# Gated cross-attention followed by a routed top-two expert feed-forward layer

A Trainium2 kernel in raw Bass, and a series of changes to it. Each change is traced through the code, then its result is given.

The kernel runs five engine blocks in raw form and orders them by semaphores whose counts grow with the sequence or tile number. In the first phase each of NB = 16 sequences gets one `body` on every engine: normalisation, query, key and value projections, the first two with three-part bf16 splits made on Pool, softmax attention, a gated residual, a second normalisation and router logits, with the tail of sequence n - 1 run inside the body of sequence n. Meanwhile SP, Pool and ACT split the expert weights into high and low fp16 parts in `wall`; the pieces in `LATE` follow after the loop through two stage buffers. DVE and PE then rank the tokens, and DVE writes the slot lists `slot_token` and `slot_dest`, from sums made on PE, and `tile_expert`. The second phase walks NT tiles: Pool gathers rows, PE, ACT and DVE run the two-layer expert in double buffers, Pool scatters the results to `y_d`, and SP reads them back for the gated sum.

## The inputs

The reference program's inputs, by name, type and shape:

~~~text
x: float32 [16, 256, 256]
ctx_1024: float32 [16, 256, 256]
g_xattn: float32 [1]
g_ffn: float32 [1]
L0_xattn_Wq: float32 [256, 256]
L0_xattn_bq: float32 [256]
L0_xattn_Wk: float32 [256, 256]
L0_xattn_bk: float32 [256]
L0_xattn_Wv: float32 [256, 256]
L0_xattn_bv: float32 [256]
L0_xattn_Wo: float32 [256, 256]
L0_xattn_bo: float32 [256]
L0_ffn_Wr: float32 [256, 8]
L0_ffn_br: float32 [8]
L0_ffn_W1: float32 [8, 256, 1024]
L0_ffn_b1: float32 [8, 1024]
L0_ffn_W2: float32 [8, 1024, 256]
L0_ffn_b2: float32 [8, 256]
~~~

## The kernel

This version passes the check below. Parts that the changes do not touch are left out, as marked.

~~~python
from contextlib import ExitStack
import concourse.bass as bass
from concourse import mybir
ALU = mybir.AluOpType
ACT = mybir.ActivationFunctionType
AX = mybir.AxisListType
F32 = mybir.dt.float32
F16 = mybir.dt.float16
BF16 = mybir.dt.bfloat16
I32 = mybir.dt.int32
ds = bass.ds
P = 128
EPS = 1e-5
WSCALE = 256.0
HSCALE = 16.0
Q_TERM = [0, 0, 1, 1, 0, 2]
K_TERM = [0, 1, 0, 1, 2, 0]
NTERM = len(Q_TERM)
def flamingo(nc, x, ctx_in, g_xattn, g_ffn, Wq, bq, Wk, bk, Wv, bv, Wo, bo, Wr, br, W1, b1, W2, b2, out):
    NB, L, D = x.shape
    E, _, H = W1.shape
    NH, DH = 16, D // 16
    C = L // P
    M = D // P
    HC = H // P
    T = NB * L
    NI = T // P
    NT = (2 * T + E * (P - 1)) // P
    KR = NTERM * DH
    BIG = 3.0e38
# ... lines 31 to 33 left out
    with ctx:
        def sem(name):
            return ctx.enter_context(nc.semaphore(name))
        def dram(name, shape, dt):
            return nc.dram_tensor(name, shape, dt, kind="Internal").ap()
        cursor = [-(-nc.sbuf_base // 64) * 64]
        def sb(name, shape, dt, at=None):
            size = 1
            for s in shape[1:]:
                size *= s
            size *= 2 if dt in (F16, BF16) else 4
            size = -(-size // 32) * 32
            where = cursor if at is None else at
            t = nc.alloc_sbuf_tensor_at(name, shape, dt, offset=where[0])
            where[0] += size
            return t
        part_d = {s: [dram(f"{s}_parts{i}", (3, D, L), BF16) for i in range(2)] for s in "qk"}
        x1_d = dram("x1_rows", (T, D), F32)
        xn2_d = dram("xn2_rows", (T, D), F32)
        y_d = dram("y_rows", (2 * T + NT * P, D), F32)
        ident = sb("ident", [P, P], F32)
        tri = sb("tri", [P, P], BF16)
        ones = sb("ones", [P, P], BF16)
        logits = sb("logits", [P, NI, E], F32)
        b1_col = sb("b1_col", [P, E * HC], F32)
        gate1 = sb("gate1", [P, NI], F32)
# ... lines 60 to 65 left out
        W_KEPT = 6
# ... lines 67 to 69 left out
        A = over
# ... lines 71 to 112 left out
        R = late
        b2_b = sb("b2_b", [P, E, D], F32, R)
        x1_all = sb("x1_all", [P, NI, D], F32, R)
        B0 = [R[0]]
        iota_e = sb("iota_e", [P, E], F32, B0)
        iota_b = sb("iota_b", [P, P], F32, B0)
        unused_row = sb("unused_row", [P, NT], F32, B0)
        tok_val = sb("tok_val", [P, NI], F32, B0)
        tok_neg = sb("tok_neg", [P, NI], F32, B0)
        t3 = sb("t3", [P, NI, E], F32, B0)
        oh1 = sb("oh1", [P, NI, E], F32, B0)
        oh2 = sb("oh2", [P, NI, E], F32, B0)
        picked = sb("picked", [P, NI, E], BF16, B0)
# ... lines 126 to 144 left out
        NHOT = 16
# ... lines 146 to 148 left out
        tsum = sb("tsum", [P, NT], F32, B0)
        tflag = sb("tflag", [P, NT], F32, B0)
        tfull = sb("tfull", [P, NT], F32, B0)
        te3 = sb("te3", [1, NT, E], F32, B0)
        wst_late = sb("wst_late", [P, M * H // 2], F32, B0)
        assert B0[0] <= wst_at, (B0[0], wst_at)
        C0 = [R[0]]
        gather_idx = [sb(f"gather_idx{i}", [P, 1], I32, C0) for i in range(2)]
        dest_idx = [sb(f"dest_idx{i}", [P, 1], I32, C0) for i in range(2)]
        xg = [sb(f"xg{i}", [P, D], F32, C0) for i in range(2)]
        xh = [sb(f"xh{i}", [P, M, P], F16, C0) for i in range(2)]
        xl = [sb(f"xl{i}", [P, M, P], F16, C0) for i in range(2)]
        hid = [sb(f"hid{i}", [P, H], F32, C0) for i in range(2)]
        hh = [sb(f"hh{i}", [P, H], F16, C0) for i in range(2)]
        hl = [sb(f"hl{i}", [P, H], F16, C0) for i in range(2)]
        yb = [sb(f"yb{i}", [P, D], F32, C0) for i in range(2)]
        assert C0[0] <= nc.sbuf_usable_end, C0[0]
        D0 = [R[0]]
        DT = 4
# ... lines 168 to 170 left out
        banks = ctx.enter_context(nc.psum_tensor("banks", [P, 8, 512], F32))
        def bank(i):
            return banks[:, i, :]
# ... lines 174 to 213 left out
        b2_full, x1_full = sem("b2_full"), sem("x1_full")
        iota_ready = sem("iota_ready")
        diff_ready, gexp_ready = sem("diff_ready"), sem("gexp_ready")
        picked_ready, rank_done = sem("picked_ready"), sem("rank_done")
        hot_ready, hot_used, lists_ready = sem("hot_ready"), sem("hot_used"), sem("lists_ready")
        idx_ready, dest_ready = sem("idx_ready"), sem("dest_ready")
        xg_full = [sem(f"xg_full{i}") for i in range(2)]
        gT_done, xh_ready, xl_ready = sem("gT_done"), sem("xh_ready"), sem("xl_ready")
        h_done, hid_ready, hh_ready, hl_ready = sem("h_done"), sem("hid_ready"), sem("hh_ready"), sem("hl_ready")
        y_done, y_ready = sem("y_done"), sem("y_ready")
        y_sent = [sem(f"y_sent{i}") for i in range(2)]
        y_back = [sem(f"y_back{i}") for i in range(2)]
        out_ready = sem("out_ready")
        out_sent = [sem(f"out_sent{i}") for i in range(2)]
        N_CONST = 11
        HOLDS = (nc.sync.engine, nc.gpsimd.engine)
        def hold(eng, s, v):
            eng.wait_ge(s, v)
            if not isinstance(v, int):
                eng.sem_inc(passed, 1)
        def wait(eng, s, v):
            if isinstance(v, int) and v <= 0:
                return
            hold(eng, s, v) if eng.engine in HOLDS else eng.wait_ge(s, v)
        def bodies(eng, body):
            body(0, 0, False, True)
            body(0, 1, False, True)
            with eng.Fori(1, NB // 2 - 1) as t:
                body(t, 0, True, True)
                body(t, 1, True, True)
            body(NB // 2 - 1, 0, False, True)
            body(NB // 2 - 1, 1, False, False)
        assert NB // 2 - 2 == W_KEPT
        def weight_at(e, w, part, a, b):
            return wall[:, ds(e, 1), w, part, a:b].rearrange("p e n -> p (e n)")
        LATE = [(e, w, half) for e in range(W_KEPT, E) for w in range(2) for half in range(2)]
        HALF = M * H // 2
        def weight_rows(e, w, half):
            if w == 0:
                return W1[e, half * P:(half + 1) * P, :]
            return W2[e, half * H // 2:(half + 1) * H // 2, :].rearrange("(c p) n -> p c n", p=P)
        def stage_view(buf, w):
            return buf[:, :] if w == 0 else buf[:, :].rearrange("p (c n) -> p c n", n=D)
# ... lines 257 to 259 left out
        def _(sp):
            def load_x(n, t, par):
                wait(sp, xn_ready, 2 * (n - 1))
                sp.dma_start(xin[par][:], x_rows[n]).then_inc(xin_full[par], 16)
                wait(sp, ctxT_done, n - 1)
                sp.dma_start(cin[par][:], ctx_rows[n]).then_inc(cin_full[par], 16)
            def parts(n, t, par):
                for name, src, cut_, dst_stored, full in (("k", kparts, k_split, k_stored, ks_full), ("q", qparts, q_split, q_stored, qs_full)):
                    wait(sp, full, 16 * NTERM * (n - 1))
                    hold(sp, cut_, n + 1)
                    sp.dma_start(part_d[name][par].rearrange("s (m p) t -> p s m t", p=P), src[:]).then_inc(dst_stored, 16)
                wait(sp, st_done, 8 * (n - 1))
                for name, terms, stored, dst, full in (("k", K_TERM, k_stored, ks, ks_full), ("q", Q_TERM, q_stored, qs, qs_full)):
                    hold(sp, stored, 16 * (n + 1))
                    for i, s in enumerate(terms):
                        sp.dma_start(dst[par][DH * i:DH * (i + 1), :, :],
                                     part_d[name][par][s].rearrange("(h d) t -> d h t", d=DH)).then_inc(full, 16)
            def results(n):
                hold(sp, x1_ready, 2 * (n + 1))
                sp.dma_start(x1_d[ds(n * L, L), :].rearrange("(c p) d -> p c d", p=P), x1b[:]).then_inc(x1_stored, 16)
                hold(sp, xn2_ready, 2 * (n + 1))
                sp.dma_start(xn2_d[ds(n * L, L), :].rearrange("(c p) d -> p c d", p=P), xn2b[:]).then_inc(xn2_stored, 16)
            def residual(n):
                wait(sp, x1_ready, 2 * n)
                sp.dma_start(xres[:], x_rows[n]).then_inc(xres_full, 16)
            sp.dma_start(xin[0][:], x_rows[0]).then_inc(xin_full[0], 16)
            sp.dma_start(cin[0][:], ctx_rows[0]).then_inc(cin_full[0], 16)
# ... lines 287 to 295 left out
            def body(t, par, weights, nxt):
                n = 2 * t + par
                static = isinstance(n, int)
                if not static or n + 2 < NB:
                    load_x(n + 2, t + 1, par)
                if weights:
                    e = t - 1
                    i = 2 * (t - 1) + par
                    for w in range(2):
                        wait(sp, w_lo, 2 * i + w)
                        if w == 0:
                            src = W1[ds(e, 1), par * P:(par + 1) * P, :].rearrange("e p n -> p (e n)")
                        else:
                            src = W2[ds(e, 1), par * H // 2:(par + 1) * H // 2, :].rearrange("e (c p) n -> p (e c) n", p=P)
                        sp.dma_start(stage_view(wst[0], w), src).then_inc(w_full, 16)
                        if w == 0 and (not static or n > 0):
                            residual(n - 1)
                elif n > 0:
                    residual(n - 1)
                for s in range(2):
                    hold(sp, nm_evac, 2 * n + s + 1)
                    sp.dma_start(qs[par][KR:KR + 1, 8 * s:8 * s + 8, :], negmax_row[s][:]).then_inc(row_full[s], 16)
                if not static or n > 0:
                    results(n - 1)
                if nxt:
                    parts(n + 1, t + par, 1 - par)
            bodies(sp, body)
            hold(sp, k_stored, 16 * NB)
            hold(sp, q_stored, 16 * NB)
            hold(sp, v_done, NB)
            residual(NB - 1)
            for i, (e, w, half) in enumerate(LATE):
                if i == 0:
                    wait(sp, w_lo, 4 * W_KEPT)
                if i == 1:
                    results(NB - 1)
                    hold(sp, lg_evac, NB)
                    hold(sp, x1_stored, 16 * NB)
                    hold(sp, xn2_stored, 16 * NB)
                    sp.dma_start(b2_b[:].rearrange("p e d -> p (e d)"), b2.rearrange("e d -> (e d)").partition_broadcast(P)).then_inc(b2_full, 16)
                if i >= 2:
                    hold(sp, late_lo, i - 1)
                sp.dma_start(stage_view(late_stage[i % 2], w), weight_rows(e, w, half)).then_inc(late_full[i % 2], 16)
            sp.dma_start(x1_all[:], x1_d.rearrange("(i p) d -> p i d", p=P)).then_inc(x1_full, 16)
            hold(sp, y_sent[0], 16 * ((NT + 1) // 2))
            hold(sp, y_sent[1], 16 * (NT // 2))
            for i in range(NI // DT):
                if i >= 2:
                    hold(sp, out_sent[i % 2], 16 * (i // 2))
                sp.dma_start(y1b[i % 2][:], y_d[i * DT * P:(i + 1) * DT * P, :].rearrange("(i p) d -> p i d", p=P)).then_inc(y_back[i % 2], 16)
                sp.dma_start(y2b[i % 2][:], y_d[T + i * DT * P:T + (i + 1) * DT * P, :].rearrange("(i p) d -> p i d", p=P)).then_inc(y_back[i % 2], 16)
            for s in range(2):
                hold(sp, out_sent[s], 16 * (NI // DT // 2))
        @block.gpsimd
        def _(pool):
            chain = [0, 0]
            def link(ins):
                chain[0] += 1
                ins.then_inc(pool_chain, 1)
                hold(pool, pool_chain, chain[0] + chain[1])
# ... lines 356 to 367 left out
            nc.gpsimd.affine_select(out=tri[:], in_=tri[:], compare_op=ALU.is_gt, fill=0.0, base=0,
                                    pattern=[[1, P]], channel_multiplier=-1).then_inc(pool_ready, 1)
            def cut(src, dst):
                link(nc.gpsimd.tensor_copy(dst[:, 0], src[:]))
                link(nc.gpsimd.tensor_tensor(rest[:], src[:], dst[:, 0], ALU.subtract))
                link(nc.gpsimd.tensor_copy(dst[:, 1], rest[:]))
                return nc.gpsimd.tensor_tensor(dst[:, 2], rest[:], dst[:, 1], ALU.subtract)
            def inverse_root(n, which):
                hold(pool, var_ready[which], n + 1)
                nc.gpsimd.tensor_tensor(rstd[which][:], var_eps[which][:], minus_half[:], ALU.pow).then_inc(rstd_ready[which], 1)
            def cut_k(n):
                hold(pool, k_evac, n + 1)
                wait(pool, k_stored, 16 * n)
                wait(pool, q_split, n)
                cut(yk, kparts).then_inc(k_split, 1)
            def cut_q(n):
                hold(pool, q_evac, n + 1)
                wait(pool, q_stored, 16 * n)
                hold(pool, k_split, n + 1)
                cut(yq, qparts).then_inc(q_split, 1)
            def residual(n):
                hold(pool, xres_full, 16 * (n + 1))
                if isinstance(n, int) and n == 0:
                    hold(pool, obias_ready, 1)
                nc.gpsimd.tensor_tensor(xres[:], xres[:], out_bias[:].unsqueeze(1).broadcast_to([P, C, D]),
                                        ALU.add).then_inc(xb_ready, 1)
            hold(pool, pool_ready, 1)
            inverse_root(0, 0)
            cut_k(0)
            cut_q(0)
            def body(t, par, weights, nxt):
                n = 2 * t + par
                post = not isinstance(n, int) or n > 0
                if nxt:
                    inverse_root(n + 1, 0)
                if weights:
                    i = 2 * (t - 1) + par
                    hold(pool, w_full, 16 * (2 * i + 1))
                    nc.gpsimd.tensor_scalar(wst[0][:], wst[0][:], WSCALE, None, ALU.mult).then_inc(w_scaled, 1)
                if post:
                    residual(n - 1)
                if weights:
                    hold(pool, w_hi, 2 * i + 1)
                    nc.gpsimd.tensor_tensor(weight_at(t - 1, 0, 1, par * HALF, (par + 1) * HALF), wst[0][:],
                                            weight_at(t - 1, 0, 0, par * HALF, (par + 1) * HALF), ALU.subtract).then_inc(w_lo, 1)
                if nxt:
                    cut_k(n + 1)
                if post:
                    inverse_root(n - 1, 1)
                if nxt:
                    cut_q(n + 1)
                if weights:
                    hold(pool, w_full, 16 * (2 * i + 2))
                    nc.gpsimd.tensor_scalar(wst[0][:], wst[0][:], WSCALE, None, ALU.mult).then_inc(w_scaled, 1)
                    hold(pool, w_hi, 2 * i + 2)
                    nc.gpsimd.tensor_tensor(weight_at(t - 1, 1, 1, par * HALF, (par + 1) * HALF), wst[0][:],
                                            weight_at(t - 1, 1, 0, par * HALF, (par + 1) * HALF), ALU.subtract).then_inc(w_lo, 1)
            PER_BODY = 6
# ... lines 426 to 430 left out
                body(t, 0, True, True)
                body(t, 1, True, True)
                assert chain[0] == was + 2 * PER_BODY
            chain[0], chain[1] = was + (NB // 2 - 2) * 2 * PER_BODY, 0
            body(NB // 2 - 1, 0, False, True)
            body(NB // 2 - 1, 1, False, False)
            def late_scale(i):
                hold(pool, late_full[i % 2], 16 * (i // 2 + 1))
                nc.gpsimd.tensor_scalar(late_stage[i % 2][:], late_stage[i % 2][:], WSCALE, None, ALU.mult).then_inc(late_scaled, 1)
            def late_low(i):
                e, w, half = LATE[i]
                hold(pool, late_hi, i + 1)
                nc.gpsimd.tensor_tensor(wall[:, e, w, 1, half * HALF:(half + 1) * HALF], late_stage[i % 2][:],
                                        wall[:, e, w, 0, half * HALF:(half + 1) * HALF], ALU.subtract).then_inc(late_lo, 1)
            late_scale(0)
            residual(NB - 1)
            inverse_root(NB - 1, 1)
            hold(pool, lg_evac, NB)
            hold(pool, x1_stored, 16 * NB)
            hold(pool, xn2_stored, 16 * NB)
            nc.gpsimd.iota(iota_e[:], [[1, E]], base=-E, channel_multiplier=0, allow_small_or_imprecise_dtypes=True)
            nc.gpsimd.iota(iota_b[:], [[1, P]], base=0, channel_multiplier=0, allow_small_or_imprecise_dtypes=True)
            nc.gpsimd.iota(unused_row[:], [[P, NT]], base=2 * T - T // 2, channel_multiplier=1, allow_small_or_imprecise_dtypes=True)
            nc.gpsimd.memset(onesf[:], 1.0)
            nc.gpsimd.iota(tok_val[:], [[P, NI]], base=-T // 2, channel_multiplier=1,
                           allow_small_or_imprecise_dtypes=True).then_inc(iota_ready, 1)
            for i in range(len(LATE)):
                if i + 1 < len(LATE):
                    late_scale(i + 1)
                late_low(i)
            hold(pool, lists_ready, 3)
            def gather(j, half, par):
                wait(pool, xg_full[par], 16 * half)
                nc.gpsimd.tensor_copy(gather_idx[par][:], slot_token[:, ds(j, 1)]).then_inc(idx_ready, 1)
                hold(pool, idx_ready, j + 1)
                wait(pool, gT_done, j - 1)
                nc.gpsimd.indirect_dma_start(xg[par][:], None, xn2_d,
                                             bass.IndirectOffsetOnAxis(gather_idx[par][:, 0:1], 0)).then_inc(xg_full[par], 16)
            def scatter(j, half, par):
                wait(pool, y_sent[par], 16 * half)
                nc.gpsimd.tensor_copy(dest_idx[par][:], slot_dest[:, ds(j, 1)]).then_inc(dest_ready, 1)
                hold(pool, dest_ready, j + 1)
                hold(pool, y_ready, j + 1)
                nc.gpsimd.indirect_dma_start(y_d, bass.IndirectOffsetOnAxis(dest_idx[par][:, 0:1], 0),
                                             yb[par][:], None).then_inc(y_sent[par], 16)
            gather(0, 0, 0)
            gather(1, 0, 1)
# ... lines 478 to 490 left out
        def _(act):
# ... lines 492 to 504 left out
            def norm_T(n):
                act.wait_ge(xT_done, n + 1)
                wait(act, q_done, n)
                nc.scalar.activation(xnT[:].rearrange("p m t -> p (m t)"), bank(2), ACT.Copy).then_inc(xT_evac, 1)
            def context_T(n):
                act.wait_ge(ctxT_done, n + 1)
                wait(act, v_done, n)
                nc.scalar.activation(ctxT[:].rearrange("p m t -> p (m t)"), bank(3), ACT.Copy).then_inc(ctxT_evac, 1)
            def biased(n, which, src, done, split, dst, evac):
                act.wait_ge(done, n + 1)
# ... lines 515 to 519 left out
            def values(n, par):
                act.wait_ge(v_done, n + 1)
                wait(act, av_mm, 8 * (n - 1))
                for c in range(C):
# ... lines 524 to 531 left out
            def attended_T(n):
                act.wait_ge(cT_done, n + 1)
                wait(act, lg_done, n)
                nc.scalar.activation(cT[:].rearrange("p m t -> p (m t)"), bank(3), ACT.Copy).then_inc(cT_evac, 1)
            def norm2_T(n):
                act.wait_ge(x2T_done, n + 1)
                act.wait_ge(o_done, n + 1)
                nc.scalar.activation(cT[:].rearrange("p m t -> p (m t)"), bank(5), ACT.Copy).then_inc(x2T_evac, 1)
            prep(0, 0)
            def body(t, par, weights, nxt):
                n = 2 * t + par
                post = not isinstance(n, int) or n > 0
                def high(w):
                    i = 2 * (2 * (t - 1) + par) + w
                    act.wait_ge(w_scaled, i + 1)
                    nc.scalar.activation(weight_at(t - 1, w, 0, par * HALF, (par + 1) * HALF), wst[0][:], ACT.Copy).then_inc(w_hi, 1)
                if weights:
                    high(0)
                if nxt:
                    prep(n + 1, 1 - par)
                if post:
                    attended_T(n - 1)
                    norm2_T(n - 1)
                for v in range(8):
                    act.wait_ge(st_done, 8 * n + v + 1)
                    wait(act, av_mm, 8 * n + v - 1)
                    nc.scalar.activation(probs[v % 2][:].rearrange("p h t -> p (h t)"),
                                         banks[:, 2 + 2 * (v % 2):4 + 2 * (v % 2), :].rearrange("p b t -> p (b t)"),
                                         ACT.Exp, scale=float(DH) ** -0.5).then_inc(exp_done, 1)
                    if weights and v == 3:
                        high(1)
            bodies(act, body)
            def late_high(i):
                e, w, half = LATE[i]
                act.wait_ge(late_scaled, i + 1)
                nc.scalar.activation(wall[:, e, w, 0, half * HALF:(half + 1) * HALF], late_stage[i % 2][:], ACT.Copy).then_inc(late_hi, 1)
            late_high(0)
            attended_T(NB - 1)
            norm2_T(NB - 1)
            for i in range(1, 2):
                late_high(i)
            act.wait_ge(diff_ready, 1)
            nc.scalar.activation(gexp[:], gexp[:], ACT.Exp).then_inc(gexp_ready, 1)
            for i in range(2, len(LATE)):
                late_high(i)
            act.wait_ge(lists_ready, 3)
            def high_x(j, par):
                act.wait_ge(gT_done, j + 1)
                wait(act, h_done, 2 * (j - 1))
                nc.scalar.activation(xh[par][:].rearrange("p m t -> p (m t)"), banks[:, par, 0:M * P], ACT.Copy,
                                     scale=WSCALE).then_inc(xh_ready, 1)
            def relu(j, par):
                e = act.value_load(tile_expert[0:1, ds(j, 1)], min_val=0, max_val=E - 1)
                wait(act, hl_ready, j - 1)
                for half in range(2):
                    act.wait_ge(h_done, 2 * j + half + 1)
                    for i in range(HC // 2):
                        c = half * (HC // 2) + i
# ... lines 590 to 607 left out
            for i in range(NI // DT):
                act.wait_ge(out_ready, i + 1)
                act.dma_start(out.rearrange("b (c p) d -> p (b c) d", p=P)[:, i * DT:(i + 1) * DT, :], y1b[i % 2][:]).then_inc(out_sent[i % 2], 16)
        @block.vector
        def _(dve):
            chain = [0, 0]
            def link(ins):
                chain[0] += 1
                ins.then_inc(dve_chain, 1)
                dve.wait_ge(dve_chain, chain[0] + chain[1])
# ... lines 618 to 620 left out
            link(nc.vector.tensor_tensor(out_bias[:], banks[:, 6, 0:D], bo_b[:], ALU.add))
            nc.vector.tensor_scalar(out_bias[:], out_bias[:], tanh_x[:], None, ALU.mult).then_inc(obias_ready, 1)
            def variance(src, which):
                for c in range(C):
# ... lines 625 to 630 left out
                link(ins)
                nc.vector.tensor_scalar(var_eps[which][:], mean_var[which][:, :, 1], EPS, None, ALU.add).then_inc(var_ready[which], 1)
            def normalize(n, src, dst, which, ready):
                dve.wait_ge(rstd_ready[which], n + 1)
                for c in range(C):
                    nc.vector.tensor_scalar(dst[:, c, :], src[:, c, :], mean_var[which][:, c, 0:1], rstd[which][:, c:c + 1],
                                            ALU.subtract, ALU.mult).then_inc(ready, 1)
            def norm1_stats(n, t, par):
                dve.wait_ge(xin_full[par], 16 * (t + 1))
                variance(xin[par], 0)
            def norm1(n, par):
                wait(dve, xT_done, n)
                normalize(n, xin[par], xn, 0, xn_ready)
# ... lines 644 to 651 left out
            def residual(n):
                dve.wait_ge(o_done, n + 1)
                dve.wait_ge(xb_ready, n + 1)
                wait(dve, x1_stored, 16 * n)
                for c in range(C):
                    nc.vector.scalar_tensor_tensor(out=x1b[:, c, :], in0=banks[:, 4, c * D:(c + 1) * D], scalar=tanh_x[:],
                                                   in1=xres[:, c, :], op0=ALU.mult, op1=ALU.add).then_inc(x1_ready, 1)
            def norm2_stats(n):
                dve.wait_ge(x1_ready, 2 * (n + 1))
                variance(x1b, 1)
            def norm2(n):
                wait(dve, xn2_stored, 16 * n)
                wait(dve, x2T_done, n)
                normalize(n, x1b, xn2b, 1, xn2_ready)
            def router(n):
                dve.wait_ge(lg_done, n + 1)
                nc.vector.tensor_tensor(logits[:, ds(n * C, C), :], banks[:, 6, 0:C * E].rearrange("p (c e) -> p c e", e=E),
                                        br_b[:].unsqueeze(1).broadcast_to([P, C, E]), ALU.add).then_inc(lg_evac, 1)
# ... lines 670 to 682 left out
            def body(t, par, weights, nxt):
                n = 2 * t + par
                post = not isinstance(n, int) or n > 0
                if nxt:
                    norm1_stats(n + 1, t + par, 1 - par)
                for u in range(16):
                    reduce(n, u)
                    if nxt and u == 1:
                        norm1(n + 1, 1 - par)
                    if post and u in (3, 4):
                        attended(n - 1, u - 3)
                    if u == 10:
                        max_row(n, 0)
                    if post and u == 11:
                        residual(n - 1)
                        norm2_stats(n - 1)
                    if post and u == 13:
                        norm2(n - 1)
                max_row(n, 1)
                if post:
                    router(n - 1)
                for g in range(4):
                    dve.wait_ge(av_mm, 8 * n + 2 * g + 2)
                    if g == 0:
                        wait(dve, tok_done, 2 * n)
                    nc.vector.tensor_copy(oT[:, g, :], banks[:, 6 + g % 2, 0:L]).then_inc(av_evac, 1)
            PER_BODY = 2 + 2 + 2
# ... lines 710 to 728 left out
            dve.wait_ge(xn2_stored, 16 * NB)
            dve.wait_ge(x1_stored, 16 * NB)
            def over_e(a):
                return a.unsqueeze(2).broadcast_to([P, NI, E])
# ... lines 733 to 741 left out
            choose(masked, best2, oh2)
            nc.vector.tensor_tensor(picked[:], oh1[:], oh2[:], ALU.add).then_inc(picked_ready, 1)
            nc.vector.tensor_tensor(gexp[:], best2[:], best1[:], ALU.subtract).then_inc(diff_ready, 1)
            dve.wait_ge(rank_done, 1)
# ... lines 746 to 773 left out
            for n in range(2 * NI):
# ... lines 775 to 778 left out
                nc.vector.tensor_scalar(hot_col[:, n % NHOT, :], iota_b[:, 0:NT], slot_col[:, k, i:i + 1], tok_val[:, i:i + 1],
                                        ALU.is_equal, ALU.mult).then_inc(hot_ready, 1)
            dve.wait_ge(gexp_ready, 1)
            link(nc.vector.tensor_scalar(index[:], gexp[:], 1.0, None, ALU.add))
# ... lines 783 to 787 left out
            link(nc.vector.tensor_reduce(tsum[0:1, :], te3[:], AX.X, ALU.add))
            nc.vector.tensor_scalar(tile_expert[:], tsum[0:1, :], float(E - 1), None, ALU.min).then_inc(lists_ready, 1)
            dve.wait_ge(hot_used, 2 * NI)
            link(nc.vector.tensor_copy(tval[:], banks[:, 2, 0:2 * NT].rearrange("p (k j) -> p k j", k=2)))
            link(nc.vector.tensor_tensor(tsum[:], tval[:, 0, :], tval[:, 1, :], ALU.add))
            link(nc.vector.tensor_scalar(tflag[:], tsum[:], 0.0, None, ALU.is_gt))
            link(nc.vector.tensor_tensor(tfull[:], tsum[:], tflag[:], ALU.subtract))
            link(nc.vector.tensor_scalar(tfull[:], tfull[:], float(T // 2), None, ALU.add))
            nc.vector.tensor_copy(slot_token[:], tfull[:]).then_inc(lists_ready, 1)
            link(nc.vector.tensor_scalar(tflag[:], tval[:, 1, :], 0.0, float(T), ALU.not_equal, ALU.mult))
            link(nc.vector.tensor_tensor(tfull[:], tfull[:], tflag[:], ALU.add))
            link(nc.vector.scalar_tensor_tensor(out=tflag[:], in0=tsum[:], scalar=0.0, in1=unused_row[:], op0=ALU.is_equal, op1=ALU.mult))
            nc.vector.tensor_tensor(slot_dest[:], tfull[:], tflag[:], ALU.add).then_inc(lists_ready, 1)
            dve.wait_ge(lists_ready, 3)
            dve.wait_ge(b2_full, 16)
            def low_x(j, par):
                dve.wait_ge(xh_ready, j + 1)
                nc.vector.scalar_tensor_tensor(out=xl[par][:].rearrange("p m t -> p (m t)"), in0=banks[:, par, 0:M * P], scalar=WSCALE,
                                               in1=xh[par][:].rearrange("p m t -> p (m t)"), op0=ALU.mult,
                                               op1=ALU.subtract).then_inc(xl_ready, 1)
            def cut_hidden(j, par):
                dve.wait_ge(hid_ready, 2 * (j + 1))
                wait(dve, y_done, j - 1)
                nc.vector.tensor_copy(hh[par][:], hid[par][:]).then_inc(hh_ready, 1)
                dve.wait_ge(hh_ready, j + 1)
                nc.vector.tensor_tensor(hl[par][:], hid[par][:], hh[par][:], ALU.subtract).then_inc(hl_ready, 1)
            def result(j, half, par):
                e = dve.value_load(tile_expert[0:1, ds(j, 1)], min_val=0, max_val=E - 1)
                dve.wait_ge(y_done, j + 1)
                wait(dve, y_sent[par], 16 * half)
                nc.vector.scalar_tensor_tensor(out=yb[par][:], in0=banks[:, 6 + par, 0:D], scalar=1.0 / HSCALE / WSCALE,
                                               in1=b2_b[:, ds(e, 1), :].rearrange("p e d -> p (e d)"), op0=ALU.mult, op1=ALU.add).then_inc(y_ready, 1)
            low_x(0, 0)
            low_x(1, 1)
            cut_hidden(0, 0)
            for j in range(2):
                low_x(j + 2, j)
                cut_hidden(j + 1, 1 - j)
                result(j, 0, j)
            with dve.Fori(1, (NT - 3) // 2) as t:
                for par in range(2):
                    low_x(2 * t + par + 2, par)
                    cut_hidden(2 * t + par + 1, 1 - par)
                    result(2 * t + par, t, par)
            for j in range(NT - 3, NT):
                if j + 2 < NT:
                    low_x(j + 2, j % 2)
                if j + 1 < NT:
                    cut_hidden(j + 1, (j + 1) % 2)
                result(j, j // 2, j % 2)
            dve.wait_ge(x1_full, 16)
            for i in range(NI // DT):
                dve.wait_ge(y_back[i % 2], 32 * (i // 2 + 1))
                for k in range(DT):
                    n = i * DT + k
                    ins = nc.vector.scalar_tensor_tensor(out=y1b[i % 2][:, k, :], in0=y1b[i % 2][:, k, :], scalar=gate1[:, n:n + 1],
# ... lines 844 to 851 left out
        def _(pe):
            pe.wait_ge(pool_ready, 1)
            pe.wait_ge(consts, 16 * N_CONST)
            NV = E * HC + 3 * M
            nc.tensor.transpose(banks[:, 7, 0:NV], oT[0:NV, 0, 0:P], ident[0:NV, 0:NV]).then_inc(b1t_done, 1)
            pe.wait_ge(bvcol_ready, 1)
            for m in range(M):
                ins = nc.tensor.matmul(banks[:, 6, 0:D], probs[0][:, m, 0:P], wo[:, m, :], start=(m == 0), stop=(m == M - 1))
            ins.then_inc(bvwo_done, 1)
            def turn(src, dst_bank, done):
                for c in range(C):
                    for m in range(M):
                        ins = nc.tensor.transpose(banks[:, dst_bank, m * L + c * P:m * L + (c + 1) * P], src[:, c, m * P:(m + 1) * P], ident[:])
                ins.then_inc(done, 1)
# ... lines 866 to 868 left out
                if isinstance(n, int):
                    wait(pe, v_evac, n)
                turn(xn, 2, xT_done)
            def context_T(n, t, par):
                pe.wait_ge(cin_full[par], 16 * (t + 1))
                wait(pe, exp_done, 8 * (n - 2) + 7)
                if isinstance(n, int):
                    wait(pe, ctxT_evac, n)
                turn(cin[par], 3, ctxT_done)
            def project_T(n, w, src, dst_bank, done):
                for m in range(M):
                    for k in range(M):
                        ins = nc.tensor.matmul(banks[:, dst_bank, m * L:(m + 1) * L], w[:, k, m * P:(m + 1) * P], src[:, k, :],
                                               start=(k == 0), stop=(k == M - 1))
                ins.then_inc(done, 1)
            def q(n):
                pe.wait_ge(xT_evac, n + 1)
                if isinstance(n, int) and n == 0:
                    pe.wait_ge(obias_ready, 1)
                wait(pe, av_evac, 4 * (n - 2) + 3)
                if isinstance(n, int):
                    wait(pe, q_evac, n)
                project_T(n, wq, xnT, 6, q_done)
            def k(n):
                pe.wait_ge(ctxT_evac, n + 1)
                if isinstance(n, int) and n == 0:
                    pe.wait_ge(biases_ready, 2)
                wait(pe, av_evac, 4 * (n - 1))
                if isinstance(n, int):
                    wait(pe, k_evac, n)
                project_T(n, wk, ctxT, 7, k_done)
            def v(n):
                pe.wait_ge(xT_evac, n + 1)
                for c in range(C):
                    for m in range(M):
                        ins = nc.tensor.matmul(banks[:, 2, c * D:(c + 1) * D], ctxT[:, m, c * P:(c + 1) * P], wv[:, m, :],
                                               start=(m == 0), stop=(m == M - 1))
                ins.then_inc(v_done, 1)
            def scores_max(n, par, u):
                hp, c = u // 2, u % 2
# ... lines 909 to 917 left out
            def turn_max(n, s, nxt):
                pe.wait_ge(mx_red, 16 * n + 8 * (s + 1))
                if s == 0:
                    if nxt:
                        pe.wait_ge(k_evac, n + 2)
                    else:
                        pe.wait_ge(av_evac, 4 * n)
                else:
                    pe.wait_ge(nm_evac, 2 * n + 1)
                for c in range(C):
                    ins = nc.tensor.matmul(banks[0:8, 7, c * P:(c + 1) * P], negmax[:, c, 8 * s:8 * s + 8], ident[:], start=True, stop=True)
                ins.then_inc(nm_done, 1)
            def scores(n, par, v_, nxt, post):
# ... lines 931 to 937 left out
                if v_ == 1 and post:
                    pe.wait_ge(x1_ready, 2 * n)
                    pe.wait_ge(x2T_evac, n)
                if v_ >= 2:
# ... lines 942 to 947 left out
            def attend(n, par, v_, post):
                g, c = v_ // 2, v_ % 2
                pe.wait_ge(exp_done, 8 * n + v_ + 1)
                if v_ == 0:
                    pe.wait_ge(v_evac, n + 1)
                    if post:
                        pe.wait_ge(lg_evac, n)
                if v_ == 2:
                    pe.wait_ge(nm_evac, 2 * n + 2)
                if c == 0 and g >= 2:
                    pe.wait_ge(av_evac, 4 * n + g - 1)
# ... lines 959 to 968 left out
            def attended_T(n, nxt):
                pe.wait_ge(cn_ready, 2 * (n + 1))
                if nxt:
                    pe.wait_ge(ctxT_evac, n + 3)
                turn(cn, 3, cT_done)
# ... lines 974 to 980 left out
            def norm2_T(n):
                pe.wait_ge(xn2_ready, 2 * (n + 1))
                turn(xn2b, 5, x2T_done)
            def router(n, nxt):
                pe.wait_ge(x2T_evac, n + 1)
                if nxt:
                    pe.wait_ge(q_evac, n + 3)
                for c in range(C):
                    for m in range(M):
# ... lines 990 to 997 left out
            def body(t, par, weights, nxt):
                n = 2 * t + par
                post = not isinstance(n, int) or n > 0
                for u in range(16):
                    scores_max(n, par, u)
                    if nxt:
                        if u == 1:
                            context_T(n + 1, t + par, 1 - par)
                        if u == 4:
                            norm_T(n + 1)
                        if u == 5:
                            k(n + 1)
                        if u == 6:
                            q(n + 1)
                        if u == 7:
                            v(n + 1)
                    if post:
                        if u in (2, 3):
                            turn_out(n - 1, u - 2)
                        if u == 8:
                            attended_T(n - 1, nxt)
                        if u == 10:
                            output(n - 1)
                        if u == 15:
                            norm2_T(n - 1)
                    if u == 9:
                        turn_max(n, 0, nxt)
                turn_max(n, 1, nxt)
                if post:
                    router(n - 1, nxt)
                for v_ in range(8):
                    scores(n, par, v_, nxt, post)
                    if v_ >= 1:
                        attend(n, par, v_ - 1, post)
                attend(n, par, 7, post)
# ... lines 1033 to 1041 left out
            nc.tensor.matmul(banks[:, 0, 0:NI * E], tri[:], flat, start=True, stop=True)
            nc.tensor.matmul(banks[:, 1, 0:NI * E], ones[:], flat, start=True, stop=True).then_inc(rank_done, 1)
            for n in range(2 * NI):
                kk, i = n // NI, n % NI
                pe.wait_ge(hot_ready, n + 1)
                nc.tensor.matmul(banks[:, 2, kk * NT:(kk + 1) * NT], hot_row[:, n % NHOT, :], hot_col[:, n % NHOT, :],
                                 start=(i == 0), stop=(i == NI - 1)).then_inc(hot_used, 1)
            pe.wait_ge(lists_ready, 3)
            pe.wait_ge(late_lo, len(LATE))
            def gathered_T(j, half, par):
                pe.wait_ge(xg_full[par], 16 * (half + 1))
                wait(pe, xl_ready, j - 1)
                for m in range(M):
                    ins = nc.tensor.transpose(banks[:, par, m * P:(m + 1) * P], xg[par][:, m * P:(m + 1) * P], ident[:])
                ins.then_inc(gT_done, 1)
            def first(j, par):
                e = pe.value_load(tile_expert[0:1, ds(j, 1)], min_val=0, max_val=E - 1)
                pe.wait_ge(xl_ready, j + 1)
                wait(pe, hid_ready, 2 * (j - 1))
                for c in range(HC):
                    half, i = c // (HC // 2), c % (HC // 2)
                    dst = banks[:, 2 + 2 * par + half, i * P:(i + 1) * P]
                    for m in range(M):
                        a = m * H + c * P
                        hi, lo = weight_at(e, 0, 0, a, a + P), weight_at(e, 0, 1, a, a + P)
                        nc.tensor.matmul(dst, hi, xh[par][:, m, :], start=(m == 0), stop=False)
                        nc.tensor.matmul(dst, hi, xl[par][:, m, :], start=False, stop=False)
                        ins = nc.tensor.matmul(dst, lo, xh[par][:, m, :], start=False, stop=(m == M - 1))
                    if i == HC // 2 - 1:
                        ins.then_inc(h_done, 1)
# ... lines 1072 to 1100 left out
_INS = ['x', 'ctx_1024', 'g_xattn', 'g_ffn', 'L0_xattn_Wq', 'L0_xattn_bq', 'L0_xattn_Wk', 'L0_xattn_bk', 'L0_xattn_Wv',
        'L0_xattn_bv', 'L0_xattn_Wo', 'L0_xattn_bo', 'L0_ffn_Wr', 'L0_ffn_br', 'L0_ffn_W1', 'L0_ffn_b1', 'L0_ffn_W2', 'L0_ffn_b2']
def kernel(**inputs):
# ... lines 1104 to 1108 left out
    for name in _INS:
        a = np.ascontiguousarray(inputs[name])
        arrays[f"in_{name}"] = a
        args.append(nc.dram_tensor(f"in_{name}", a.shape, mybir.dt.from_np(a.dtype), kind="ExternalInput").ap())
    out = nc.dram_tensor("out_dram", inputs["x"].shape, F32, kind="ExternalOutput").ap()
# ... lines 1114 to 1117 left out
~~~

## The check

Each version is built for the chip and then run in the instruction-level simulator with its race detector on. The run must end, and the outputs must be finite and agree with the reference within bounds. A version can fail by a data race (a PSUM bank conflict among them), a semaphore race, a deadlock, NaN or inf, wrong values, a read of memory that it has not written, or a refusal by the build. The simulator fills memory that was never written with NaN and refuses most reads of bytes that still belong to an earlier tile.

## Change 1, to the kernel above

~~~diff
--- before.py
+++ after.py
@@ -50,7 +50,7 @@
         part_d = {s: [dram(f"{s}_parts{i}", (3, D, L), BF16) for i in range(2)] for s in "qk"}
         x1_d = dram("x1_rows", (T, D), F32)
         xn2_d = dram("xn2_rows", (T, D), F32)
-        y_d = dram("y_rows", (2 * T + NT * P, D), F32)
+        y_d = dram("y_rows", (2 * T + P, D), F32)
         ident = sb("ident", [P, P], F32)
         tri = sb("tri", [P, P], BF16)
         ones = sb("ones", [P, P], BF16)
@@ -116,7 +116,7 @@
         B0 = [R[0]]
         iota_e = sb("iota_e", [P, E], F32, B0)
         iota_b = sb("iota_b", [P, P], F32, B0)
-        unused_row = sb("unused_row", [P, NT], F32, B0)
+        iota_p = sb("iota_p", [P, 1], F32, B0)
         tok_val = sb("tok_val", [P, NI], F32, B0)
         tok_neg = sb("tok_neg", [P, NI], F32, B0)
         t3 = sb("t3", [P, NI, E], F32, B0)
@@ -323,11 +323,11 @@
             hold(sp, k_stored, 16 * NB)
             hold(sp, q_stored, 16 * NB)
             hold(sp, v_done, NB)
-            residual(NB - 1)
             for i, (e, w, half) in enumerate(LATE):
                 if i == 0:
                     wait(sp, w_lo, 4 * W_KEPT)
                 if i == 1:
+                    residual(NB - 1)
                     results(NB - 1)
                     hold(sp, lg_evac, NB)
                     hold(sp, x1_stored, 16 * NB)
@@ -434,6 +434,8 @@
             chain[0], chain[1] = was + (NB // 2 - 2) * 2 * PER_BODY, 0
             body(NB // 2 - 1, 0, False, True)
             body(NB // 2 - 1, 1, False, False)
+            residual(NB - 1)
+            inverse_root(NB - 1, 1)
             def late_scale(i):
                 hold(pool, late_full[i % 2], 16 * (i // 2 + 1))
                 nc.gpsimd.tensor_scalar(late_stage[i % 2][:], late_stage[i % 2][:], WSCALE, None, ALU.mult).then_inc(late_scaled, 1)
@@ -443,14 +445,12 @@
                 nc.gpsimd.tensor_tensor(wall[:, e, w, 1, half * HALF:(half + 1) * HALF], late_stage[i % 2][:],
                                         wall[:, e, w, 0, half * HALF:(half + 1) * HALF], ALU.subtract).then_inc(late_lo, 1)
             late_scale(0)
-            residual(NB - 1)
-            inverse_root(NB - 1, 1)
             hold(pool, lg_evac, NB)
             hold(pool, x1_stored, 16 * NB)
             hold(pool, xn2_stored, 16 * NB)
             nc.gpsimd.iota(iota_e[:], [[1, E]], base=-E, channel_multiplier=0, allow_small_or_imprecise_dtypes=True)
             nc.gpsimd.iota(iota_b[:], [[1, P]], base=0, channel_multiplier=0, allow_small_or_imprecise_dtypes=True)
-            nc.gpsimd.iota(unused_row[:], [[P, NT]], base=2 * T - T // 2, channel_multiplier=1, allow_small_or_imprecise_dtypes=True)
+            nc.gpsimd.iota(iota_p[:], [[0, 1]], base=0, channel_multiplier=1, allow_small_or_imprecise_dtypes=True)
             nc.gpsimd.memset(onesf[:], 1.0)
             nc.gpsimd.iota(tok_val[:], [[P, NI]], base=-T // 2, channel_multiplier=1,
                            allow_small_or_imprecise_dtypes=True).then_inc(iota_ready, 1)
@@ -458,7 +458,7 @@
                 if i + 1 < len(LATE):
                     late_scale(i + 1)
                 late_low(i)
-            hold(pool, lists_ready, 3)
+            hold(pool, lists_ready, 2)
             def gather(j, half, par):
                 wait(pool, xg_full[par], 16 * half)
                 nc.gpsimd.tensor_copy(gather_idx[par][:], slot_token[:, ds(j, 1)]).then_inc(idx_ready, 1)
@@ -568,11 +568,11 @@
             late_high(0)
             attended_T(NB - 1)
             norm2_T(NB - 1)
-            for i in range(1, 2):
+            for i in range(1, 3):
                 late_high(i)
             act.wait_ge(diff_ready, 1)
             nc.scalar.activation(gexp[:], gexp[:], ACT.Exp).then_inc(gexp_ready, 1)
-            for i in range(2, len(LATE)):
+            for i in range(3, len(LATE)):
                 late_high(i)
             act.wait_ge(lists_ready, 3)
             def high_x(j, par):
@@ -796,7 +796,8 @@
             nc.vector.tensor_copy(slot_token[:], tfull[:]).then_inc(lists_ready, 1)
             link(nc.vector.tensor_scalar(tflag[:], tval[:, 1, :], 0.0, float(T), ALU.not_equal, ALU.mult))
             link(nc.vector.tensor_tensor(tfull[:], tfull[:], tflag[:], ALU.add))
-            link(nc.vector.scalar_tensor_tensor(out=tflag[:], in0=tsum[:], scalar=0.0, in1=unused_row[:], op0=ALU.is_equal, op1=ALU.mult))
+            link(nc.vector.tensor_scalar(iota_p[:], iota_p[:], float(2 * T - T // 2), None, ALU.add))
+            link(nc.vector.tensor_scalar(tflag[:], tsum[:], 0.0, iota_p[:, 0:1], ALU.is_equal, ALU.mult))
             nc.vector.tensor_tensor(slot_dest[:], tfull[:], tflag[:], ALU.add).then_inc(lists_ready, 1)
             dve.wait_ge(lists_ready, 3)
             dve.wait_ge(b2_full, 16)
~~~

The change has unused slots share P rows of `y_d`, replaces `unused_row` with `iota_p`, lowers pool's `lists_ready` wait to 2, and moves the last `residual`, `inverse_root` and a `late_high` call. Two things are to be checked: whether SP ever reads back the rows of `y_d` that unused slots share, and whether pool can reach `late_scale(0)` without needing anything ACT issues after `late_high(0)`.

SP reads `y_d` back in slices that start at `i * DT * P` and `T + i * DT * P` and end at row 2T. For an unused slot `tsum` is 0, so `tfull` is T/2 and `tflag` is 2T - T/2 + p; the destination is row 2T + p, p below 128. The shared rows are never read, which does not order the scatters in flight that write them.

Pool now issues `inverse_root(NB - 1, 1)` ahead of `late_scale(0)`. It holds for `var_ready[1]` at 16, which DVE's `norm2_stats(15)` raises after `x1_ready` reaches 32. That needs DVE's `residual(15)`, which waits for `o_done` at 16. `o_done` marks PE's use of `cT`, since ACT's `norm2_T` waits for it before reusing `cT`. ACT fills `cT` in `attended_T(15)`, behind `late_high(0)`, which waits for `late_scaled` at 1. `late_scale(0)` is the first to raise it, behind `inverse_root` on Pool. The circle is closed.

The `lists_ready` wait of 2 is a second fault: `gather` may write `xg[0]` while DVE uses `iota_p`, and `B0` and `C0` both start at `R[0]`. The lists need the last router, so the circle comes first.

Verdict: it deadlocks.

Result: the version deadlocked.

~~~text
DeadlockException: Deadlock detected!
simulate(): machine quiescent with 43 timeline(s) still parked — deadlock:
  core 0 I-1494: parked on SemWait { wait: SyncWait { sync_type: semaphore, id: 168, ant_name: Some("late_scaled"), wait_mode: sem_ge_imm, wait_value: Some(1), wait_reg: None }, receive_overhead_ns: 8 }
  core 0 I-1496: parked on DeviceAcquire { device: Engine { engine: Activation, component: WAIT_STAGE }, role: OTHER, parts: DeviceParts { mask: 65535, mode: 0 } }
  core 0 I-2765: parked on SemWait { wait: SyncWait { sync_type: semaphore, id: 150, ant_name: Some("o_done"), wait_mode: sem_ge_imm, wait_value: Some(16), wait_reg: None }, receive_overhead_ns: 11 }
  core 0 I-4780: parked on DeviceAcquire { device: Engine { engine: PE, component: WAIT_STAGE }, role: OTHER, parts: DeviceParts { mask: 65535, mode: 0 } }
[cut]
~~~

## Change 2, to the kernel above

This one passes the check and is taken as given; a later change starts from it.

~~~diff
--- before.py
+++ after.py
@@ -152,10 +152,11 @@
         te3 = sb("te3", [1, NT, E], F32, B0)
         wst_late = sb("wst_late", [P, M * H // 2], F32, B0)
         assert B0[0] <= wst_at, (B0[0], wst_at)
+        RING = 4
         C0 = [R[0]]
-        gather_idx = [sb(f"gather_idx{i}", [P, 1], I32, C0) for i in range(2)]
+        gather_idx = [sb(f"gather_idx{i}", [P, 1], I32, C0) for i in range(RING)]
         dest_idx = [sb(f"dest_idx{i}", [P, 1], I32, C0) for i in range(2)]
-        xg = [sb(f"xg{i}", [P, D], F32, C0) for i in range(2)]
+        xg = [sb(f"xg{i}", [P, D], F32, C0) for i in range(RING)]
         xh = [sb(f"xh{i}", [P, M, P], F16, C0) for i in range(2)]
         xl = [sb(f"xl{i}", [P, M, P], F16, C0) for i in range(2)]
         hid = [sb(f"hid{i}", [P, H], F32, C0) for i in range(2)]
~~~

## Change 3, to the kernel above

~~~diff
--- before.py
+++ after.py
@@ -266,18 +266,18 @@
             def parts(n, t, par):
                 for name, src, cut_, dst_stored, full in (("k", kparts, k_split, k_stored, ks_full), ("q", qparts, q_split, q_stored, qs_full)):
                     wait(sp, full, 16 * NTERM * (n - 1))
-                    hold(sp, cut_, n + 1)
+                    sp.wait_ge(cut_, n + 1)
                     sp.dma_start(part_d[name][par].rearrange("s (m p) t -> p s m t", p=P), src[:]).then_inc(dst_stored, 16)
                 wait(sp, st_done, 8 * (n - 1))
                 for name, terms, stored, dst, full in (("k", K_TERM, k_stored, ks, ks_full), ("q", Q_TERM, q_stored, qs, qs_full)):
-                    hold(sp, stored, 16 * (n + 1))
+                    sp.wait_ge(stored, 16 * (n + 1))
                     for i, s in enumerate(terms):
                         sp.dma_start(dst[par][DH * i:DH * (i + 1), :, :],
                                      part_d[name][par][s].rearrange("(h d) t -> d h t", d=DH)).then_inc(full, 16)
             def results(n):
-                hold(sp, x1_ready, 2 * (n + 1))
+                sp.wait_ge(x1_ready, 2 * (n + 1))
                 sp.dma_start(x1_d[ds(n * L, L), :].rearrange("(c p) d -> p c d", p=P), x1b[:]).then_inc(x1_stored, 16)
-                hold(sp, xn2_ready, 2 * (n + 1))
+                sp.wait_ge(xn2_ready, 2 * (n + 1))
                 sp.dma_start(xn2_d[ds(n * L, L), :].rearrange("(c p) d -> p c d", p=P), xn2b[:]).then_inc(xn2_stored, 16)
             def residual(n):
                 wait(sp, x1_ready, 2 * n)
@@ -313,35 +313,35 @@
                 elif n > 0:
                     residual(n - 1)
                 for s in range(2):
-                    hold(sp, nm_evac, 2 * n + s + 1)
+                    sp.wait_ge(nm_evac, 2 * n + s + 1)
                     sp.dma_start(qs[par][KR:KR + 1, 8 * s:8 * s + 8, :], negmax_row[s][:]).then_inc(row_full[s], 16)
                 if not static or n > 0:
                     results(n - 1)
                 if nxt:
                     parts(n + 1, t + par, 1 - par)
             bodies(sp, body)
-            hold(sp, k_stored, 16 * NB)
-            hold(sp, q_stored, 16 * NB)
-            hold(sp, v_done, NB)
-            residual(NB - 1)
+            sp.wait_ge(k_stored, 16 * NB)
+            sp.wait_ge(q_stored, 16 * NB)
+            sp.wait_ge(v_done, NB)
             for i, (e, w, half) in enumerate(LATE):
                 if i == 0:
                     wait(sp, w_lo, 4 * W_KEPT)
                 if i == 1:
+                    residual(NB - 1)
                     results(NB - 1)
-                    hold(sp, lg_evac, NB)
-                    hold(sp, x1_stored, 16 * NB)
-                    hold(sp, xn2_stored, 16 * NB)
+                    sp.wait_ge(lg_evac, NB)
+                    sp.wait_ge(x1_stored, 16 * NB)
+                    sp.wait_ge(xn2_stored, 16 * NB)
                     sp.dma_start(b2_b[:].rearrange("p e d -> p (e d)"), b2.rearrange("e d -> (e d)").partition_broadcast(P)).then_inc(b2_full, 16)
                 if i >= 2:
-                    hold(sp, late_lo, i - 1)
+                    sp.wait_ge(late_lo, i - 1)
                 sp.dma_start(stage_view(late_stage[i % 2], w), weight_rows(e, w, half)).then_inc(late_full[i % 2], 16)
             sp.dma_start(x1_all[:], x1_d.rearrange("(i p) d -> p i d", p=P)).then_inc(x1_full, 16)
-            hold(sp, y_sent[0], 16 * ((NT + 1) // 2))
-            hold(sp, y_sent[1], 16 * (NT // 2))
+            sp.wait_ge(y_sent[0], 16 * ((NT + 1) // 2))
+            sp.wait_ge(y_sent[1], 16 * (NT // 2))
             for i in range(NI // DT):
                 if i >= 2:
-                    hold(sp, out_sent[i % 2], 16 * (i // 2))
+                    sp.wait_ge(out_sent[i % 2], 16 * (i // 2))
                 sp.dma_start(y1b[i % 2][:], y_d[i * DT * P:(i + 1) * DT * P, :].rearrange("(i p) d -> p i d", p=P)).then_inc(y_back[i % 2], 16)
                 sp.dma_start(y2b[i % 2][:], y_d[T + i * DT * P:T + (i + 1) * DT * P, :].rearrange("(i p) d -> p i d", p=P)).then_inc(y_back[i % 2], 16)
             for s in range(2):
~~~

The change turns most of SP's direct `hold` calls into plain `sp.wait_ge`, without the increment of `passed`, and issues `residual(NB - 1)` after the first `LATE` load. Two things are to be checked: whether each SP DMA stays ordered behind its register-valued wait without that increment, and whether the later load of `xres` can complete without depending on work that itself waits for `xres_full`.

`hold` issues `eng.wait_ge(s, v)` and then, for a register value, `eng.sem_inc(passed, 1)`; the increment follows the wait and adds no condition to the DMA. In `parts`, `sp.wait_ge(cut_, n + 1)` still stands directly ahead of the store, and `sp.wait_ge(stored, 16 * (n + 1))` ahead of the six reloads. The Trainium skill's page on DMA says that the issuing sequencer carries out a semaphore wait before dispatch. SP therefore dispatches no such DMA before its count is there.

SP issues the first `LATE` load after `w_lo` reaches 24, two from each of twelve weight bodies. `residual(15)` then waits for `x1_ready` at 30, raised by DVE's `residual(14)`, whose own `xres` load SP issued inside body 15; DVE has then read the old `xres`.

Pool takes the same order: `late_scale(0)` needs only `late_full[0]` at 16, and `residual(15)` then holds for `xres_full` at 256. ACT's `late_high(0)` is served before that hold, so `attended_T(15)` can follow. `results(15)`, with `x1_ready` at 32, stands behind the `xres` load, so nothing that load needs waits for it.

Verdict: it passes the check.

Result: the version passed the check.

## Change 4, on top of change 2

~~~diff
--- before.py
+++ after.py
@@ -218,7 +218,7 @@
         picked_ready, rank_done = sem("picked_ready"), sem("rank_done")
         hot_ready, hot_used, lists_ready = sem("hot_ready"), sem("hot_used"), sem("lists_ready")
         idx_ready, dest_ready = sem("idx_ready"), sem("dest_ready")
-        xg_full = [sem(f"xg_full{i}") for i in range(2)]
+        xg_full = [sem(f"xg_full{i}") for i in range(RING)]
         gT_done, xh_ready, xl_ready = sem("gT_done"), sem("xh_ready"), sem("xl_ready")
         h_done, hid_ready, hh_ready, hl_ready = sem("h_done"), sem("hid_ready"), sem("hh_ready"), sem("hl_ready")
         y_done, y_ready = sem("y_done"), sem("y_ready")
@@ -245,6 +245,15 @@
             body(NB // 2 - 1, 0, False, True)
             body(NB // 2 - 1, 1, False, False)
         assert NB // 2 - 2 == W_KEPT
+        def tiles(eng, step):
+            for j in range(RING):
+                step(j, 0, j, False)
+            laps = NT // RING - 1
+            with eng.Fori(1, laps) as t:
+                for i in range(RING):
+                    step(RING * t + i, t, i, False)
+            for j in range(RING * laps, NT):
+                step(j, j // RING, j % RING, j + RING >= NT)
         def weight_at(e, w, part, a, b):
             return wall[:, ds(e, 1), w, part, a:b].rearrange("p e n -> p (e n)")
         LATE = [(e, w, half) for e in range(W_KEPT, E) for w in range(2) for half in range(2)]
@@ -821,21 +830,13 @@
             low_x(0, 0)
             low_x(1, 1)
             cut_hidden(0, 0)
-            for j in range(2):
-                low_x(j + 2, j)
-                cut_hidden(j + 1, 1 - j)
-                result(j, 0, j)
-            with dve.Fori(1, (NT - 3) // 2) as t:
-                for par in range(2):
-                    low_x(2 * t + par + 2, par)
-                    cut_hidden(2 * t + par + 1, 1 - par)
-                    result(2 * t + par, t, par)
-            for j in range(NT - 3, NT):
-                if j + 2 < NT:
-                    low_x(j + 2, j % 2)
-                if j + 1 < NT:
-                    cut_hidden(j + 1, (j + 1) % 2)
-                result(j, j // 2, j % 2)
+            def step(j, t, i, last):
+                if not isinstance(j, int) or j + 2 < NT:
+                    low_x(j + 2, i % 2)
+                if not isinstance(j, int) or j + 1 < NT:
+                    cut_hidden(j + 1, 1 - i % 2)
+                result(j, 2 * t + i // 2, i % 2)
+            tiles(dve, step)
             dve.wait_ge(x1_full, 16)
             for i in range(NI // DT):
                 dve.wait_ge(y_back[i % 2], 32 * (i // 2 + 1))
~~~

The change creates `RING` `xg_full` semaphores and rewrites DVE's tile loop through a new helper, `tiles`, that takes `RING` tiles per lap. Two things are to be checked: whether the static and looped calls of `step` cover tiles 0 to `NT - 1` once each, in order, and whether `2 * t + i // 2` and `i % 2` give `result` the right `y_sent` count and buffer for every tile.

`tiles` first steps j = 0 to 3. `eng.Fori(1, laps)` ends before `laps`, the convention of `bodies`, where `Fori(1, NB // 2 - 1)` is followed by body `NB // 2 - 1`. A lap takes 4t to 4t + 3, so the loop covers 4 to 4 * laps - 1, and the last range runs from `RING * laps` to NT - 1. Every tile comes once, rising. Since 4 * laps is no more than NT - 4, a looped j is no more than NT - 5, and `low_x(j + 2, ...)` needs no guard there; the static guards end `low_x` and `cut_hidden` at tile NT - 1.

`result` waits for `y_sent[par]` at `16 * half`, and each `scatter` adds 16 for its buffer, so tile j needs half = j // 2 and buffer j % 2. With j = 4t + i, j // 2 is `2 * t + i // 2` and j % 2 is `i % 2`; the static calls pass `j // RING` and `j % RING`, and j = 6 gives t = 1, i = 2, half 3 and buffer 0. `low_x` gets the parity of j + 2, and `cut_hidden` that of j + 1. Their waits are computed from j itself, so laps of four leave those counts unchanged.

Verdict: it passes the check.

Result: the version passed the check.
